# Decoder layer: softmax denominators folded into the exponent, with a credit-based filler schedule, earlier context loads and reworked weight buffering

A Trainium2 kernel in Tile, reviewed for correctness before it was run.

## The reference

~~~python
import numpy as np
import jax
import jax.numpy as jnp
def _softmax(x, axis=-1):
    return jax.nn.softmax(x, axis=axis)
def _gelu(x):
    return jax.nn.gelu(x, approximate=True)
def _silu(x):
    return jax.nn.silu(x)
def _sigmoid(x):
    return jax.nn.sigmoid(x)
def _layernorm(x, axis=-1, eps=1e-05):
    m = jnp.mean(x, axis=axis, keepdims=True)
    v = jnp.var(x, axis=axis, keepdims=True)
    return (x - m) / jnp.sqrt(v + eps)
def _scatter_add(tgt, idx, src, axis=0):
    return tgt.at[idx].add(src)
def _segment_sum(src, seg, n):
    return jax.ops.segment_sum(src, seg, n)
kernel_name = 'mk_decoder_preln_d1_seqx_r4_af1ab0'
def setup_inputs(seed: int=0):
    np.random.seed(seed)
    _w = jnp.asarray
    def _rec_inputs():
        import jax
        import jax.numpy as jnp
        _rk = jax.random.key(seed)
        x = -0.000125 + 0.9999 * jax.random.normal(jax.random.fold_in(_rk, 1), (2, 512, 1024), jnp.float32)
        _lenS = 512 - jax.random.randint(jax.random.fold_in(_rk, 7), (2,), 0, max(1, 512 // 4) + 1, jnp.int32)
        _lenS2 = 1024 - jax.random.randint(jax.random.fold_in(_rk, 8), (2,), 0, max(1, 1024 // 4) + 1, jnp.int32)
        _ctx_4096P = jax.random.normal(jax.random.fold_in(_rk, 11), (2, 16, 1024), jnp.float32)
        _ctx_4096c = jax.random.dirichlet(jax.random.fold_in(_rk, 511), 0.3 * jnp.ones((16,), jnp.float32), (2, 1024))
        _ctx_4096t = jnp.einsum('bsk,bkd->bsd', _ctx_4096c, _ctx_4096P)
        _ctx_4096t = _ctx_4096t * jax.lax.rsqrt(jnp.mean(jnp.square(_ctx_4096t)) + 1e-12) * 0.953939
        ctx_4096 = -5.72187e-05 + 0.999849 * (_ctx_4096t + 0.3 * jax.random.normal(jax.random.fold_in(_rk, 611), (2, 1024, 1024), jnp.float32))
        return (x, ctx_4096)
    x, ctx_4096 = _rec_inputs()
    def _L0_attn_setup():
        import jax, jax.numpy as jnp
        import numpy as np
        import math
        D_MODEL = 1024
        NUM_HEADS = 32
        NUM_KV_HEADS = 8
        HEAD_DIM = D_MODEL // NUM_HEADS
        GROUP = NUM_HEADS // NUM_KV_HEADS
        SEQ_LEN = 512
        BATCH = 2
        ROPE_THETA = 10000.0
        def apply_rope(x, start_pos=0):
            b, h, s, hd = x.shape
            inv_freq = 1.0 / ROPE_THETA ** (jnp.arange(0, hd, 2, dtype=jnp.float32) / hd)
            pos = jnp.arange(start_pos, start_pos + s, dtype=jnp.float32)
            ang = pos[:, None] * inv_freq[None, :]
            cos = jnp.cos(ang).astype(x.dtype)
            sin = jnp.sin(ang).astype(x.dtype)
            xr = x[..., 0::2]
            xi = x[..., 1::2]
            out_r = xr * cos - xi * sin
            out_i = xr * sin + xi * cos
            return jnp.stack([out_r, out_i], axis=-1).reshape(b, h, s, hd)
        key = jax.random.key(seed)
        ks = jax.random.split(key, 5)
        qkv_dim = HEAD_DIM * (NUM_HEADS + 2 * NUM_KV_HEADS)
        scale = 1.0 / math.sqrt(D_MODEL)
        return {'x': jax.random.normal(ks[0], (BATCH, SEQ_LEN, D_MODEL), jnp.float32), 'w_qkv': jax.random.normal(ks[1], (qkv_dim, D_MODEL), jnp.float32) * scale, 'b_qkv': jax.random.normal(ks[2], (qkv_dim,), jnp.float32) * 0.01, 'w_o': jax.random.normal(ks[3], (D_MODEL, D_MODEL), jnp.float32) * scale, 'b_o': jax.random.normal(ks[4], (D_MODEL,), jnp.float32) * 0.01}
    _L0_attn_all = _L0_attn_setup()
    _L0_attn_in = {k: v for k, v in _L0_attn_all.items() if k in ('w_qkv', 'b_qkv', 'w_o', 'b_o')}
    del _L0_attn_all
    def _L0_xattn_setup():
        import jax, jax.numpy as jnp
        import numpy as np
        QMIN = 0.0
        QMAX = 255.0
        def fake_quant(x, scale, zp):
            s = scale.reshape(())
            z = zp.reshape(())
            q = jnp.clip(jnp.round(x / s + z), QMIN, QMAX)
            return (q - z) * s
        key = jax.random.key(seed)
        k1, k2 = jax.random.split(key)
        B, M, K, N = (4, 512, 1024, 1024)
        x1 = jax.random.normal(k1, (B, M, K), dtype=jnp.float32)
        x2 = jax.random.normal(k2, (B, K, N), dtype=jnp.float32)
        x1_scale = jnp.full((1,), 8.0 / 255.0, dtype=jnp.float32)
        x1_zp = jnp.full((1,), 128.0, dtype=jnp.float32)
        x2_scale = jnp.full((1,), 8.0 / 255.0, dtype=jnp.float32)
        x2_zp = jnp.full((1,), 128.0, dtype=jnp.float32)
        return {'x1': x1, 'x2': x2, 'x1_scale': x1_scale, 'x1_zp': x1_zp, 'x2_scale': x2_scale, 'x2_zp': x2_zp}
    _L0_xattn_all = _L0_xattn_setup()
    _L0_xattn_in = {k: v for k, v in _L0_xattn_all.items() if k in ('x1_scale', 'x1_zp', 'x2_scale', 'x2_zp')}
    del _L0_xattn_all
    def _L0_ffn_setup():
        import jax, jax.numpy as jnp
        import numpy as np
        import math
        B, S, IN, OUT = (4, 512, 1024, 1024)
        E, R, K = (8, 64, 128)
        SCALE = 64.0 / 64.0
        MULTIPLIER = 1.0
        key = jax.random.key(seed)
        ks = jax.random.split(key, 6)
        return {'x': jax.random.normal(ks[0], (B, S, IN), jnp.float32), 'W_org': jax.random.normal(ks[1], (OUT, IN), jnp.float32) * 0.02, 'lora_down': jax.random.normal(ks[2], (E, IN, R), jnp.float32) * 0.02, 'lora_up': jax.random.normal(ks[3], (E, R, OUT), jnp.float32) * 0.02, 'lora_keys': jax.random.normal(ks[4], (E, K), jnp.float32), 'Wq': jax.random.normal(ks[5], (K, IN), jnp.float32) * 0.02}
    _L0_ffn_all = _L0_ffn_setup()
    _L0_ffn_in = {k: v for k, v in _L0_ffn_all.items() if k in ('W_org', 'lora_down', 'lora_up', 'lora_keys', 'Wq')}
    del _L0_ffn_all
    return {'x': x, 'ctx_4096': ctx_4096, 'L0_attn_w_qkv': _L0_attn_in['w_qkv'], 'L0_attn_b_qkv': _L0_attn_in['b_qkv'], 'L0_attn_w_o': _L0_attn_in['w_o'], 'L0_attn_b_o': _L0_attn_in['b_o'], 'L0_xattn_x1_scale': _L0_xattn_in['x1_scale'], 'L0_xattn_x1_zp': _L0_xattn_in['x1_zp'], 'L0_xattn_x2_scale': _L0_xattn_in['x2_scale'], 'L0_xattn_x2_zp': _L0_xattn_in['x2_zp'], 'L0_ffn_W_org': _L0_ffn_in['W_org'], 'L0_ffn_lora_down': _L0_ffn_in['lora_down'], 'L0_ffn_lora_up': _L0_ffn_in['lora_up'], 'L0_ffn_lora_keys': _L0_ffn_in['lora_keys'], 'L0_ffn_Wq': _L0_ffn_in['Wq']}
def reference(x, ctx_4096, L0_attn_w_qkv, L0_attn_b_qkv, L0_attn_w_o, L0_attn_b_o, L0_xattn_x1_scale, L0_xattn_x1_zp, L0_xattn_x2_scale, L0_xattn_x2_zp, L0_ffn_W_org, L0_ffn_lora_down, L0_ffn_lora_up, L0_ffn_lora_keys, L0_ffn_Wq):
    import jax
    import jax.numpy as jnp
    def _L0_attn_ref(x, w_qkv, b_qkv, w_o, b_o):
        import jax, jax.numpy as jnp
        import numpy as np
        import math
        D_MODEL = 1024
        NUM_HEADS = 32
        NUM_KV_HEADS = 8
        HEAD_DIM = D_MODEL // NUM_HEADS
        GROUP = NUM_HEADS // NUM_KV_HEADS
        SEQ_LEN = 512
        BATCH = 2
        ROPE_THETA = 10000.0
        def apply_rope(x, start_pos=0):
            b, h, s, hd = x.shape
            inv_freq = 1.0 / ROPE_THETA ** (jnp.arange(0, hd, 2, dtype=jnp.float32) / hd)
            pos = jnp.arange(start_pos, start_pos + s, dtype=jnp.float32)
            ang = pos[:, None] * inv_freq[None, :]
            cos = jnp.cos(ang).astype(x.dtype)
            sin = jnp.sin(ang).astype(x.dtype)
            xr = x[..., 0::2]
            xi = x[..., 1::2]
            out_r = xr * cos - xi * sin
            out_i = xr * sin + xi * cos
            return jnp.stack([out_r, out_i], axis=-1).reshape(b, h, s, hd)
        bs, seq_len, d_model = x.shape
        qkv = x @ w_qkv.T + b_qkv
        q_dim = NUM_HEADS * HEAD_DIM
        kv_dim = NUM_KV_HEADS * HEAD_DIM
        q, k, v = jnp.split(qkv, [q_dim, q_dim + kv_dim], axis=-1)
        q = q.reshape(bs, seq_len, NUM_HEADS, HEAD_DIM).transpose(0, 2, 1, 3)
        k = k.reshape(bs, seq_len, NUM_KV_HEADS, HEAD_DIM).transpose(0, 2, 1, 3)
        v = v.reshape(bs, seq_len, NUM_KV_HEADS, HEAD_DIM).transpose(0, 2, 1, 3)
        q = apply_rope(q, 0)
        k = apply_rope(k, 0)
        k = jnp.repeat(k, GROUP, axis=1)
        v = jnp.repeat(v, GROUP, axis=1)
        scores = jnp.einsum('bhqd,bhkd->bhqk', q, k) / math.sqrt(HEAD_DIM)
        causal = jnp.tril(jnp.ones((seq_len, seq_len), dtype=bool))
        scores = jnp.where(causal[None, None, :, :], scores, jnp.float32(-1e+20))
        attn = jax.nn.softmax(scores, axis=-1)
        out = jnp.einsum('bhqk,bhkd->bhqd', attn, v)
        out = out.transpose(0, 2, 1, 3).reshape(bs, seq_len, d_model)
        return out @ w_o.T + b_o
    def _L0_xattn_ref(x1, x2, x1_scale, x1_zp, x2_scale, x2_zp):
        import jax, jax.numpy as jnp
        import numpy as np
        QMIN = 0.0
        QMAX = 255.0
        def fake_quant(x, scale, zp):
            s = scale.reshape(())
            z = zp.reshape(())
            q = jnp.clip(jnp.round(x / s + z), QMIN, QMAX)
            return (q - z) * s
        q1 = fake_quant(x1, x1_scale, x1_zp)
        q2 = fake_quant(x2, x2_scale, x2_zp)
        return jnp.matmul(q1, q2)
    def _L0_ffn_ref(x, W_org, lora_down, lora_up, lora_keys, Wq):
        import jax, jax.numpy as jnp
        import numpy as np
        import math
        B, S, IN, OUT = (4, 512, 1024, 1024)
        E, R, K = (8, 64, 128)
        SCALE = 64.0 / 64.0
        MULTIPLIER = 1.0
        base = jnp.einsum('bsi,oi->bso', x, W_org)
        q = jnp.einsum('bi,ki->bk', x.mean(axis=1), Wq)
        scores = jnp.einsum('bk,ek->be', q, lora_keys) / math.sqrt(K)
        coeffs = jax.nn.softmax(scores, axis=-1)
        h = jnp.einsum('bsi,eir->bser', x, lora_down)
        delta = jnp.einsum('be,bser,ero->bso', coeffs, h, lora_up)
        return base + delta * (SCALE * MULTIPLIER)
    x = x + _L0_attn_ref(_layernorm(x, axis=-1), L0_attn_w_qkv, L0_attn_b_qkv, L0_attn_w_o, L0_attn_b_o)
    x = x + _L0_xattn_ref(_layernorm(x, axis=-1), ctx_4096, L0_xattn_x1_scale, L0_xattn_x1_zp, L0_xattn_x2_scale, L0_xattn_x2_zp)
    x = x + _L0_ffn_ref(_layernorm(x, axis=-1), L0_ffn_W_org, L0_ffn_lora_down, L0_ffn_lora_up, L0_ffn_lora_keys, L0_ffn_Wq)
    return x
_drawn_inputs = setup_inputs
def setup_inputs(seed=0):
    import zlib
    import numpy as np
    out = dict(_drawn_inputs(seed))
    spreads = {}
    factors = {'L0_attn_b_qkv': 3.943,
     'L0_attn_b_o': 4.196,
     'L0_ffn_lora_down': 8.0,
     'L0_ffn_lora_up': 8.0,
     'L0_ffn_lora_keys': 8.0,
     'L0_ffn_Wq': 8.0}
    for name, (base, spread) in spreads.items():
        noise = np.random.default_rng([zlib.crc32(name.encode()), seed]).standard_normal(out[name].shape)
        drawn = base * np.exp(spread * noise) if base else spread * noise
        out[name] = jnp.asarray(drawn.astype(out[name].dtype))
    for name, factor in factors.items():
        out[name] = (out[name] * factor).astype(out[name].dtype)
    return out
~~~

## The kernel before

This version read memory that it had not written, or went out of bounds:

~~~text
RuntimeError: Attempt to read data for sbuf tensor oT0_734 (id: 115) accessed memory that's uninitialized
~~~

~~~python
import math
from contextlib import ExitStack
import concourse.bass as bass
import concourse.tile as tile
from concourse import mybir
from concourse.masks import make_identity
from concourse._compat import with_exitstack
F32 = mybir.dt.float32
BF16 = mybir.dt.bfloat16
AF = mybir.ActivationFunctionType
ALU = mybir.AluOpType
AX = mybir.AxisListType
P = 128
B, S, D = 2, 512, 1024
NH, NKV, HD = 32, 8, 32
CTX = 1024
E, R = 8, 64
KD = 128
NT = S // P
NK = D // P
NC = NH * HD // P
KV = NKV * HD
EPS = 1e-5
QMIN, QMAX = 0.0, 255.0
ROUND = 1.5 * 2.0**23
MASKED = -1e20
BIG = 3.0e38
HALF = 128.0
RING = 12
FILL_S = (1.7, 2.2, 2.7, 3.2)
FILL_T = (2.3, 1.9, 1.4, 0.9)
@with_exitstack
def kernel_body(
    ctx: ExitStack,
    tc: tile.TileContext,
    x: bass.AP,
    cx: bass.AP,
    wqT: bass.AP,
    wkvT: bass.AP,
    bqk: bass.AP,
    bv: bass.AP,
    woT: bass.AP,
    bo: bass.AP,
    qp: bass.AP,
    worgT: bass.AP,
    down: bass.AP,
    up: bass.AP,
    keysT: bass.AP,
    wqfT: bass.AP,
    cos: bass.AP,
    sin: bass.AP,
    out: bass.AP,
):
    nc = tc.nc
    ctx.enter_context(tc.manual_schedule(engines={mybir.EngineType.PE}))
    stack = ctx.enter_context(ExitStack())
    pool = lambda name, bufs, on=stack, **kw: on.enter_context(tc.tile_pool(name=name, bufs=bufs, **kw))
    PSUM = bass.MemoryType.PSUM
    const = pool("const", 1)
    ring = pool("ring", RING)
    act = pool("act", 3)
    xres = pool("xres", 1)
    xnp = pool("xn", 2)
    small = pool("small", 2)
    ps_mm = pool("ps_mm", 2, space=PSUM)
    attn = ExitStack()
    kvp = pool("kv", 2, attn)
    qtp = pool("qt", 8, attn)
    rope = pool("rope", 2, attn)
    ptp = pool("pt", 1, attn)
    ps_sc = pool("ps_sc", 1, attn, space=PSUM)
    ps_pv = pool("ps_pv", 1, attn, space=PSUM)
    def constant(shape, name, dtype=F32):
        return const.tile(shape, dtype, tag=name, name=name)
    def load_x(dst, i):
        nc.sync.dma_start(dst, x[i * P : (i + 1) * P, :])
    xt = [xres.tile([P, D], F32, tag=f"x{t}", name=f"x0_{t}") for t in range(NT)]
    for t in range(NT):
        load_x(xt[t], t)
    bqk_sb = constant([P, NC + 2], "bqk_sb")
    nc.scalar.dma_start(bqk_sb, bqk)
    bv_sb = constant([P, KV], "bv_sb")
    nc.scalar.dma_start(bv_sb, bv.broadcast_to([P, KV]))
    cos_sb = constant([P, S], "cos_sb")
    nc.scalar.dma_start(cos_sb, cos)
    sin_sb = constant([P, S], "sin_sb")
    nc.scalar.dma_start(sin_sb, sin)
    qp_sb = constant([P, 4], "qp_sb")
    nc.scalar.dma_start(qp_sb, qp.broadcast_to([P, 4]))
    keys_sb = constant([P, E], "keys_sb")
    nc.scalar.dma_start(keys_sb, keysT)
    ident = constant([P, P], "ident")
    make_identity(nc, ident)
    identb = constant([P, P], "identb", BF16)
    nc.vector.tensor_copy(identb, ident)
    ones = constant([P, P], "ones")
    nc.gpsimd.memset(ones, 1.0)
    onesb = constant([P, P], "onesb", BF16)
    nc.gpsimd.memset(onesb, 1.0)
    power = constant([P, 1], "power")
    nc.gpsimd.memset(power, -0.5)
    mask = constant([P, S], "mask", BF16)
    nc.gpsimd.memset(mask, 0.0)
    nc.gpsimd.affine_select(
        out=mask[:, S - P :],
        in_=mask[:, S - P :],
        compare_op=ALU.is_ge,
        fill=MASKED,
        base=0,
        pattern=[[-1, P]],
        channel_multiplier=1,
    )
    terms = []
    for i in range(2):
        m = constant([P, NT, 4, 32], f"terms{i}", BF16)
        nc.gpsimd.memset(m, 0.0)
        terms.append(m)
    inv_s = constant([P, 2], "inv_s")
    nc.vector.reciprocal(inv_s[:, 0:1], qp_sb[:, 0:1])
    nc.vector.reciprocal(inv_s[:, 1:2], qp_sb[:, 2:3])
    z_off = constant([P, 2], "z_off")
    for w in range(2):
        nc.vector.tensor_scalar(
            z_off[:, w : w + 1], qp_sb[:, 2 * w + 1 : 2 * w + 2], -1.0, HALF, ALU.mult, ALU.add
        )
    s12 = constant([P, 1], "s12")
    nc.vector.tensor_tensor(s12, qp_sb[:, 0:1], qp_sb[:, 2:3], ALU.mult)
    zs = constant([P, 2], "zs")
    nc.vector.tensor_scalar(zs, z_off, s12, None, ALU.mult)
    zz = constant([P, 1], "zz")
    nc.vector.tensor_scalar(zz, z_off[:, 0:1], zs[:, 1:2], float(CTX), ALU.mult, ALU.mult)
    def load_tiles(src, name, cols, per, width):
        rows = src.shape[0]
        tiles = []
        for j in range(rows // P // per):
            w = ring.tile([P, per, width], F32, tag="w", name=f"{name}{j}")
            nc.sync.dma_start(
                w, src[j * per * P : (j + 1) * per * P, cols].rearrange("(c p) n -> p c n", p=P)
            )
            tiles.append(w)
        return lambda k: tiles[k // per][:, k % per, :]
    def load_rows(src, name):
        n = src.shape[1]
        return load_tiles(src, name, slice(0, n), 1024 // n, n)
    turn = [0]
    def evacuate(dst, src):
        turn[0] ^= 1
        if turn[0]:
            nc.scalar.copy(dst, src)
        else:
            nc.vector.tensor_copy(dst, src)
    def moments(src, name):
        st = small.tile([P, 2, 6], F32, tag="bnst", name=f"st_{name}")
        for h in range(2):
            nc.vector.bn_stats(st[:, h, :], src[:, h * 512 : (h + 1) * 512])
        mv = small.tile([P, 2], F32, tag="mv", name=f"mv_{name}")
        nc.vector.bn_aggr(mv, st.rearrange("p a b -> p (a b)"))
        rstd = small.tile([P, 1], F32, tag="rstd", name=f"rstd_{name}")
        nc.vector.tensor_scalar(rstd, mv[:, 1:2], EPS, None, ALU.add)
        nc.gpsimd.tensor_tensor(rstd, rstd, power, ALU.pow)
        return mv[:, 0:1], rstd
    def layernorm(dst, src, name):
        mean, rstd = moments(src, name)
        nc.vector.tensor_scalar(dst, src, mean, rstd, ALU.subtract, ALU.mult)
    def transpose_f32(dst, t, src, name):
        for g in range(NK // 4):
            ps = ps_mm.tile([P, 4, P], F32, tag="mm", name=f"tr_{name}_{g}")
            for j in range(4):
                k = 4 * g + j
                nc.tensor.transpose(ps[:, j, :], src[:, k * P : (k + 1) * P], ident)
                yield 0.11
            evacuate(dst[:, 4 * g : 4 * g + 4, t * P : (t + 1) * P], ps)
    queue = []
    done = set()
    def step():
        key, gen = queue[0]
        try:
            return next(gen)
        except StopIteration:
            queue.pop(0)
            done.add(key)
            return 0.0
    def fill(us):
        while queue and us > 0:
            us -= step()
    def need(key):
        while key not in done:
            step()
    swap = [i ^ 1 for i in range(32)]
    xT, kTs, vs, qTs = {}, {}, {}, {}
    def rotate(dst, ps, bias_col, name):
        raw = rope.tile([P, S], F32, tag="raw", name=f"raw_{name}")
        nc.scalar.activation(raw, ps, AF.Identity, bias=bqk_sb[:, bias_col : bias_col + 1])
        sh = rope.tile([P, S], F32, tag="sh", name=f"sh_{name}", bufs=1)
        nc.vector.stream_shuffle(sh, raw, swap)
        nc.gpsimd.tensor_tensor(raw, raw, cos_sb, ALU.mult)
        nc.vector.tensor_tensor(sh, sh, sin_sb, ALU.mult)
        nc.vector.tensor_tensor(dst, raw, sh, ALU.add)
    def g_project(dst, b, w, bias_col, name):
        ps = ps_mm.tile([P, S], F32, tag="mm", name=f"pj_{name}")
        for k in range(NK):
            nc.tensor.matmul(ps, w(k), xT[b][:, k, :], start=(k == 0), stop=(k == NK - 1))
            yield 0.86
        rotate(dst, ps, bias_col, name)
    def g_k(b):
        kTs[b] = kvp.tile([P, 2, S], F32, tag="kT", name=f"kT{b}")
        for c in range(2):
            yield from g_project(kTs[b][:, c, :], b, wk[c], NC + c, f"k{b}_{c}")
    def g_q(b, c):
        qTs[b, c] = qtp.tile([P, S], F32, tag="qT", name=f"qT{b}_{c}")
        yield from g_project(qTs[b, c], b, wq[c], c, f"q{b}_{c}")
    def g_v(b, tiles=range(NT)):
        if b not in vs:
            vs[b] = kvp.tile([P, NT, KV], F32, tag="v", name=f"v{b}")
        for t in tiles:
            ps = ps_mm.tile([P, KV], F32, tag="mm", name=f"v_{b}_{t}")
            for k in range(NK):
                nc.tensor.matmul(
                    ps, xT[b][:, k, t * P : (t + 1) * P], wv(k), start=(k == 0), stop=(k == NK - 1)
                )
                yield 0.43
            nc.vector.tensor_tensor(vs[b][:, t, :], ps, bv_sb, ALU.add)
    wvs = load_tiles(wkvT, "wv", slice(KV, 2 * KV), 4, KV)
    wv = wvs
    wk = [load_tiles(wkvT, f"wk{c}_", slice(c * P, (c + 1) * P), NK, P) for c in range(2)]
    wq = [load_tiles(wqT, f"wq{c}_", slice(c * P, (c + 1) * P), NK, P) for c in range(NC)]
    def load_bo(on, name):
        t = on.tile([P, D], F32, tag="xn" if on is xnp else "w", name=name)
        nc.scalar.dma_start(t, bo.broadcast_to([P, D]))
        return t
    bo_sb = load_bo(ring, "bo0")
    xT[0] = act.tile([P, NK, S], F32, tag="act", name="xT0")
    for t in range(NT):
        xn = xnp.tile([P, D], F32, tag="xn", name=f"xn_a{t}")
        layernorm(xn, xt[t], f"a{t}")
        for _ in transpose_f32(xT[0], t, xn, f"a{t}"):
            pass
        nc.gpsimd.tensor_tensor(xt[t], xt[t], bo_sb, ALU.add)
        for _ in g_v(0, [t]):
            pass
    for g in (g_k(0), g_q(0, 0), g_q(0, 1)):
        for _ in g:
            pass
    def g_x1():
        xT[1] = act.tile([P, NK, S], F32, tag="act", name="xT1")
        ready = []
        for t in range(NT + 1):
            if t < NT:
                xn = xnp.tile([P, D], F32, tag="xn", name=f"xn_a{NT + t}")
                load_x(xn, NT + t)
                layernorm(xn, xn, f"a{NT + t}")
                ready.append(xn)
            if t:
                yield from transpose_f32(xT[1], t - 1, ready[t - 1], f"a{NT + t - 1}")
    scale = 1.0 / math.sqrt(HD)
    negm, mT, pts, pvs, dens, oT = {}, {}, {}, {}, {}, {}
    def row(s):
        return slice(32 * s, 32 * s + 32)
    def scores(g, t):
        b, c = divmod(g, NC)
        klen = (t + 1) * P
        if g not in negm:
            negm[g] = small.tile([P, NT, 4], F32, tag="negm", name=f"negm{g}")
        sc = ps_sc.tile([P, 4, S], F32, tag="sc", name=f"sc{g}_{t}")
        for s in range(4):
            nc.tensor.matmul(
                sc[:, s, :klen],
                qTs[b, c][row(s), t * P : (t + 1) * P],
                kTs[b][row(s), c // 4, :klen],
                start=True,
                stop=True,
            )
        junk = small.tile([P, S], BF16, tag="junk", name=f"junk{g}_{t}", bufs=1)
        for s in range(4):
            nc.vector.tensor_tensor_reduce(
                out=junk[:, :klen],
                in0=sc[:, s, :klen],
                in1=mask[:, S - klen :],
                scale=-1.0,
                scalar=BIG,
                op0=ALU.add,
                op1=ALU.min,
                accum_out=negm[g][:, t, s : s + 1],
            )
    def split(g):
        m = terms[g % 2]
        rest = small.tile([P, NT, 4], F32, tag="rest", name=f"rest{g}")
        nc.gpsimd.tensor_copy(m[:, :, :, 0], negm[g])
        nc.gpsimd.tensor_tensor(rest, negm[g], m[:, :, :, 0], ALU.subtract)
        nc.gpsimd.tensor_copy(m[:, :, :, 1], rest)
        nc.gpsimd.tensor_tensor(m[:, :, :, 2], rest, m[:, :, :, 1], ALU.subtract)
    def turn_terms(g):
        ps = ps_mm.tile([P, NT, P], BF16, tag="mm", name=f"tm{g}")
        for t in range(NT):
            nc.tensor.transpose(
                ps[:, t, :], terms[g % 2][:, t, :, :].rearrange("p a b -> p (a b)"), identb
            )
        mT[g] = small.tile([P, S], BF16, tag="mT", name=f"mT{g}")
        nc.scalar.copy(mT[g], ps.rearrange("p a b -> p (a b)"))
    def weights(g, kb):
        b, c = divmod(g, NC)
        n = S - kb * P
        sc = ps_sc.tile([P, 4, S], F32, tag="sc", name=f"st{g}_{kb}")
        for s in range(4):
            nc.tensor.matmul(
                sc[:, s, :n],
                kTs[b][row(s), c // 4, kb * P : (kb + 1) * P],
                qTs[b, c][row(s), kb * P :],
                start=True,
                stop=False,
            )
        for s in range(4):
            nc.tensor.matmul(
                sc[:, s, :n],
                onesb[32 * s : 32 * s + 3, :],
                mT[g][32 * s : 32 * s + 3, kb * P :],
                start=False,
                stop=True,
            )
        pt = ptp.tile([P, 4, n], F32, tag=f"pt{kb}", name=f"pt{g}_{kb}")
        nc.scalar.activation(pt, sc[:, :, :n], AF.Exp, scale=scale)
        nc.gpsimd.affine_select(
            out=pt[:, :, :P],
            in_=pt[:, :, :P],
            compare_op=ALU.is_ge,
            fill=0.0,
            base=0,
            pattern=[[0, 4], [1, P]],
            channel_multiplier=-1,
        )
        pts[g, kb] = pt
    def attend(g, kb):
        b, c = divmod(g, NC)
        if kb == 0:
            pvs[g] = ps_pv.tile([P, S], F32, tag="pv", name=f"pv{g}")
            dens[g] = ps_pv.tile([P, S], F32, tag="den", name=f"den{g}")
        pt = pts.pop((g, kb))
        for dst, own in ((dens[g], False), (pvs[g], True)):
            for s in range(4):
                h = 4 * (c // 4) + s
                nc.tensor.matmul(
                    dst[row(s), kb * P :],
                    vs[b][:, kb, h * HD : (h + 1) * HD] if own else ones[:, :HD],
                    pt[:, s, :],
                    start=(kb == 0),
                    stop=(kb == NT - 1),
                )
    def normalise(g):
        b, c = divmod(g, NC)
        if c == 0:
            oT[b] = act.tile([P, NC, S], F32, tag="act", name=f"oT{b}")
        turned = small.tile([P, S // 32, 32], F32, tag="turned", name=f"turned{g}", bufs=1)
        nc.vector.transpose(turned.rearrange("p a b -> p (a b)"), dens[g])
        inv = small.tile([P, S // 32], F32, tag="inv", name=f"inv{g}")
        nc.vector.reciprocal(inv, turned[:, :, 0])
        nc.vector.transpose(turned, inv.unsqueeze(2).broadcast_to([P, S // 32, 32]))
        nc.vector.tensor_tensor(
            oT[b][:, c, :], pvs[g], turned.rearrange("p a b -> p (a b)"), ALU.mult
        )
    q1T, x3T, q2, corr, xs, hs = {}, {}, {}, {}, {}, {}
    row_sum = {}
    def load_ctx(b, tiles):
        q2[b] = [t[:, c, :] for t in tiles for c in range(t.shape[1])]
        for k in range(CTX // P):
            raw = xnp.tile([P, D], F32, tag="xn", name=f"ctx{b}_{k}")
            nc.sync.dma_start(raw, cx[b][k * P : (k + 1) * P, :])
            nc.scalar.activation(raw, raw, AF.Identity, bias=qp_sb[:, 3:4], scale=inv_s[:, 1:2])
            nc.gpsimd.tensor_scalar(raw, raw, QMIN, QMAX, ALU.max, ALU.min)
            nc.vector.tensor_scalar(
                q2[b][k], raw, ROUND, ROUND + HALF, ALU.add, ALU.subtract
            )
    def g_columns(b):
        corr[b] = const.tile([P, D], F32, tag="corr", name=f"corr{b}")
        for h in range(2):
            cols = slice(h * 512, (h + 1) * 512)
            ps = ps_mm.tile([P, 512], F32, tag="mm", name=f"cs{b}_{h}")
            for k in range(CTX // P):
                nc.tensor.matmul(
                    ps, onesb, q2[b][k][:, cols], start=(k == 0), stop=(k == CTX // P - 1)
                )
                yield 0.22
            nc.scalar.activation(corr[b][:, cols], ps, AF.Identity, scale=zs[:, 0:1])
    def g_tokens(b, t, h, terms_, name, how):
        cols = slice(h * 512, (h + 1) * 512)
        ps = ps_mm.tile([P, 512], F32, tag="mm", name=f"{name}{b}_{t}_{h}")
        for k, (l, r) in enumerate(terms_):
            nc.tensor.matmul(
                ps, l[:, t * P : (t + 1) * P], r[:, cols], start=(k == 0), stop=(k == len(terms_) - 1)
            )
            yield 0.22 if how == "ctx" else 0.86
        xh = xs[b][t][:, cols]
        if how == "ctx":
            nc.vector.scalar_tensor_tensor(xh, ps, s12, xh, ALU.mult, ALU.add)
        else:
            nc.vector.tensor_tensor(xh, xh, ps, ALU.add)
    a1 = {}
    def quantize_rows(b, t):
        name = f"b{b}_{t}"
        xi = xs[b][t]
        mean, rstd = moments(xi, name)
        nc.vector.tensor_scalar(rstd, rstd, inv_s[:, 0:1], None, ALU.mult)
        off = small.tile([P, 1], F32, tag="off", name=f"off_{name}")
        nc.vector.scalar_tensor_tensor(off, mean, rstd, qp_sb[:, 1:2], ALU.mult, ALU.subtract)
        nc.vector.tensor_scalar(off, off, -1.0, None, ALU.mult)
        xn = xnp.tile([P, D], F32, tag="xn", name=f"xn_{name}")
        nc.vector.tensor_scalar(xn, xi, rstd, off, ALU.mult, ALU.add)
        nc.vector.tensor_scalar(xn, xn, QMIN, QMAX, ALU.max, ALU.min)
        a = small.tile([P, D], BF16, tag="a1", name=f"a1_{name}")
        nc.vector.tensor_scalar(a, xn, ROUND, ROUND + HALF, ALU.add, ALU.subtract)
        a1[b, t] = a
        total = small.tile([P, 1], F32, tag="total", name=f"total_{name}")
        nc.scalar.activation(xn, a, AF.Copy, accum_out=total)
        nc.vector.tensor_scalar(total, total, zs[:, 1:2], zz, ALU.mult, ALU.add)
        nc.vector.scalar_tensor_tensor(xi, xi, total, corr[b], ALU.add, ALU.add)
    def g_turn_a(b, t):
        if b not in q1T:
            q1T[b] = act.tile([P, NK, S], BF16, tag="act", name=f"q1T{b}")
        ps = ps_mm.tile([P, NK, P], BF16, tag="mm", name=f"ta{b}_{t}")
        for k in range(NK):
            nc.tensor.transpose(ps[:, k, :], a1[b, t][:, k * P : (k + 1) * P], identb)
            yield 0.06
        evacuate(q1T[b][:, :, t * P : (t + 1) * P], ps)
    x3 = {}
    def norm_rows(b, t):
        xn = xnp.tile([P, D], F32, tag="xn", name=f"xn_c{b}_{t}")
        layernorm(xn, xs[b][t], f"c{b}_{t}")
        x3[b, t] = xn
    xsums = {}
    def g_turn_x(b, t):
        if b not in x3T:
            x3T[b] = act.tile([P, NK, S], F32, tag="act", name=f"x3T{b}")
            xsums[b] = small.tile([P, NT, NK], F32, tag="xsums", name=f"xsums{b}")
        yield from transpose_f32(x3T[b], t, x3.pop((b, t)), f"c{b}_{t}")
        nc.vector.tensor_reduce(
            xsums[b][:, t, :], x3T[b][:, :, t * P : (t + 1) * P], AX.X, ALU.add
        )
    coefs = {}
    NE = E * R // P
    kscale = 1.0 / (S * math.sqrt(KD))
    def g_route(b):
        xsum = small.tile([P, NK], F32, tag="xsum", name=f"xsum{b}")
        nc.vector.tensor_reduce(xsum, xsums[b].rearrange("p t k -> p k t"), AX.X, ALU.add)
        psq = ps_mm.tile([P, 1], F32, tag="mm", name=f"psq{b}")
        for k in range(NK):
            nc.tensor.matmul(
                psq, wqf_sb[:, k, :], xsum[:, k : k + 1], start=(k == 0), stop=(k == NK - 1)
            )
            yield 0.25
        qcol = small.tile([P, 1], F32, tag="qcol", name=f"qcol{b}")
        nc.vector.tensor_copy(qcol, psq)
        qrep = small.tile([P, P], F32, tag="qrep", name=f"qrep{b}", bufs=1)
        nc.vector.tensor_scalar(qrep, ones, qcol, None, ALU.mult)
        coefs[b] = qrep
    def g_route2(b):
        pss = ps_mm.tile([P, E], F32, tag="mm", name=f"pss{b}")
        nc.tensor.matmul(pss, coefs[b], keys_sb, start=True, stop=True)
        yield 0.3
        rmax = small.tile([P, 1], F32, tag="rmax", name=f"rmax{b}")
        nc.vector.tensor_reduce(rmax, pss, AX.X, ALU.max)
        nc.vector.tensor_scalar(rmax, rmax, -kscale, None, ALU.mult)
        ex = small.tile([P, E], F32, tag="ex", name=f"ex{b}")
        rden = small.tile([P, 1], F32, tag="rden", name=f"rden{b}")
        nc.scalar.activation(ex, pss, AF.Exp, bias=rmax, scale=kscale, accum_out=rden)
        nc.vector.reciprocal(rden, rden)
        coef = small.tile([P, NE], F32, tag="coef", name=f"coef{b}")
        pairs = ex.rearrange("p (j e) -> p j e", e=2)
        for e in range(2):
            half = slice(e * R, (e + 1) * R)
            nc.vector.tensor_scalar(
                coef[half, :], pairs[half, :, e], rden[half, :], None, ALU.mult
            )
        coefs[b] = coef
    def g_hidden(b, j, wdown):
        if j % 2 == 0:
            hs[b, j // 2] = ring.tile([P, 2, S], F32, tag="w", name=f"hs{b}_{j // 2}")
        ps = ps_mm.tile([P, S], F32, tag="mm", name=f"h{b}_{j}")
        for k in range(NK):
            nc.tensor.matmul(
                ps,
                wdown(k)[:, j * P : (j + 1) * P],
                x3T[b][:, k, :],
                start=(k == 0),
                stop=(k == NK - 1),
            )
            yield 0.86
        nc.scalar.activation(hs[b, j // 2][:, j % 2, :], ps, AF.Copy, scale=coefs[b][:, j : j + 1])
    def g_post(b, wo):
        i0 = b * NT
        def W(t, h):
            return g_tokens(b, t, h, [(oT[b][:, k, :], wo(k)) for k in range(NC)], "wo", "")
        def C(t, h):
            return g_tokens(
                b, t, h, [(q1T[b][:, k, :], q2[b][k]) for k in range(NK)], "ct", "ctx"
            )
        def B_(t, h):
            return g_tokens(b, t, h, [(x3T[b][:, k, :], worg(k)) for k in range(NK)], "wb", "")
        def U(t, h):
            return g_tokens(
                b, t, h, [(hs[b, j // 2][:, j % 2, :], wup(j)) for j in range(NE)], "up", ""
            )
        yield from g_columns(b)
        for t in range(NT):
            yield from W(t, 0)
            yield from W(t, 1)
            quantize_rows(b, t)
            if t:
                yield from g_turn_a(b, t - 1)
        worg = load_rows(worgT, f"worg{b}_")
        wdown = load_rows(down, f"down{b}_")
        for t in range(NT):
            if t == NT - 1:
                yield from g_turn_a(b, t)
            yield from C(t, 0)
            yield from C(t, 1)
            norm_rows(b, t)
            if t > 1:
                yield from g_turn_x(b, t - 2)
        for t in range(NT):
            if t < 2:
                yield from g_turn_x(b, t + 2)
            yield from B_(t, 0)
            yield from B_(t, 1)
            if t == 1:
                yield from g_route(b)
        yield from g_route2(b)
        wup = load_rows(up, f"up{b}_")
        for j in range(NE):
            yield from g_hidden(b, j, wdown)
        for t in range(NT):
            for h in range(2):
                yield from U(t, h)
            nc.sync.dma_start(out[(i0 + t) * P : (i0 + t + 1) * P, :], xs[b][t])
    wqf_sb = constant([P, NK, KD], "wqf_sb")
    queue += [(("q", 2), g_q(0, 2)), ("x1", g_x1()), (("q", 3), g_q(0, 3)), ("v1", g_v(1)), ("k1", g_k(1))]
    queue += [(("q", c), g_q(0, c)) for c in range(4, NC)]
    queue += [(("q", NC + c), g_q(1, c)) for c in range(NC)]
    done.update({("q", 0), ("q", 1)})
    def g_first():
        nc.sync.dma_start(wqf_sb, wqfT.rearrange("(c p) n -> p c n", p=P))
        wo = load_rows(woT, "wo0_")
        load_ctx(0, [ring.tile([P, 2, D], BF16, tag="w", name=f"q2_0_{i}") for i in range(4)])
        xs[0] = xt
        yield from g_post(0, wo)
    queue.append(("post0", g_first()))
    last = B * NC
    for g in range(last + 1):
        for j in range(NT):
            t = NT - 1 - j
            if g < last:
                if j == 0:
                    need(("q", min(g + 1, last - 1)))
                scores(g, t)
            if j == 0 and g:
                attend_last = g >= 2
                if attend_last:
                    attend(g - 2, NT - 1)
                    normalise(g - 2)
                fill(FILL_S[t] / 2)
                turn_terms(g - 1)
                fill(FILL_S[t] / 2)
            else:
                fill(FILL_S[t])
            if g:
                weights(g - 1, j)
                if j:
                    attend(g - 1, j - 1)
                fill(FILL_T[j])
        if g < last:
            split(g)
    attend(last - 1, NT - 1)
    normalise(last - 1)
    attn.close()
    tail = pool("tail", 13)
    xs[1] = []
    bo_sb = load_bo(xnp, "bo1")
    for t in range(NT):
        xi = tail.tile([P, D], F32, tag="w", name=f"x1_{t}")
        load_x(xi, NT + t)
        nc.gpsimd.tensor_tensor(xi, xi, bo_sb, ALU.add)
        xs[1].append(xi)
    tiles = []
    for k in range(NC):
        w = tail.tile([P, D], F32, tag="w", name=f"wo1_{k}")
        nc.sync.dma_start(w, woT[k * P : (k + 1) * P, :])
        tiles.append(w)
    load_ctx(1, [act.tile([P, CTX // P, D], BF16, tag="act", name="q2_1")])
    queue.append(("post1", g_post(1, lambda k: tiles[k])))
    need("post1")
_OUTS = [((B * S, D), "float32")]
def _layout(i):
    import numpy as np
    f32 = np.float32
    w, bias = np.asarray(i["L0_attn_w_qkv"]), np.asarray(i["L0_attn_b_qkv"])
    heads = [4 * (4 * (c // 4) + s) + c % 4 for c in range(NC) for s in range(4)]
    perm = np.concatenate([np.arange(h * HD, (h + 1) * HD) for h in heads])
    qd = NH * HD
    inv_freq = 1.0 / np.power(f32(10000.0), np.arange(0, HD, 2, dtype=f32) / f32(HD))
    ang = np.arange(S, dtype=f32)[None, :] * inv_freq.astype(f32)[:, None]
    cos = np.tile(np.repeat(np.cos(ang), 2, axis=0), (P // HD, 1))
    sign = np.tile(np.array([-1.0, 1.0], f32), P // 2)[:, None]
    sin = np.tile(np.repeat(np.sin(ang), 2, axis=0), (P // HD, 1)) * sign
    qk_bias = np.concatenate([bias[:qd][perm], bias[qd : qd + KV]])
    given = {
        "x": np.asarray(i["x"]).reshape(B * S, D),
        "ctx": np.asarray(i["ctx_4096"]),
        "wqT": w[:qd][perm].T,
        "wkvT": w[qd:].T,
        "bqk": qk_bias.reshape(NC + 2, P).T,
        "bv": bias[qd + KV :].reshape(1, KV),
        "woT": np.asarray(i["L0_attn_w_o"]).T[perm],
        "bo": np.asarray(i["L0_attn_b_o"]).reshape(1, D),
        "qp": np.concatenate(
            [np.asarray(i[f"L0_xattn_{n}"]).reshape(1) for n in ("x1_scale", "x1_zp", "x2_scale", "x2_zp")]
        ).reshape(1, 4),
        "worgT": np.asarray(i["L0_ffn_W_org"]).T,
        "down": np.asarray(i["L0_ffn_lora_down"]).transpose(1, 0, 2).reshape(D, E * R),
        "up": np.asarray(i["L0_ffn_lora_up"]).reshape(E * R, D),
        "keysT": np.asarray(i["L0_ffn_lora_keys"]).T,
        "wqfT": np.asarray(i["L0_ffn_Wq"]).T,
        "cos": cos.astype(f32),
        "sin": sin.astype(f32),
    }
    return {f"in_{n}_dram": np.ascontiguousarray(a) for n, a in given.items()}
def kernel(**inputs):
    import numpy as _np
    import concourse.bacc as _bacc
    import concourse.tile as _tile
    from concourse import mybir as _mybir
    from concourse.bass_utils import run_bass_kernel_spmd as _run
    nc = _bacc.Bacc("TRN2", target_bir_lowering=False, num_devices=1)
    arrays = _layout(inputs)
    args = []
    for name, a in arrays.items():
        args.append(nc.dram_tensor(name, a.shape, _mybir.dt.from_np(a.dtype), kind="ExternalInput").ap())
    for i, (shape, dtype) in enumerate(_OUTS):
        dt = _mybir.dt.from_np(_np.dtype(dtype))
        args.append(nc.dram_tensor(f"out_{i}_dram", shape, dt, kind="ExternalOutput").ap())
    with _tile.TileContext(nc) as tc:
        kernel_body(tc, *args)
    r = _run(nc, [arrays], core_ids=[0])
    return r.results[0]["out_0_dram"].reshape(B, S, D)
~~~

## The change

The change takes the softmax denominator off the PE. Each score row is exponentiated once on ScalarE for its sum, and `negm - ln(sum)` is fed through the bf16 terms, so the transposed weights arrive already normalised and `attend` only evacuates. The freed PSUM bank gives `ps_mm` a third buffer. Filler work is paced by a running credit, and `post0` is held until batch 0's attention output is complete. Context quantisation and weight loads are spread over the loop, and `wqf` moves from a constant into the weight ring.

~~~diff
--- before.py
+++ after.py
@@ -26,10 +26,12 @@
 MASKED = -1e20
 BIG = 3.0e38
 HALF = 128.0
 RING = 12
-FILL_S = (1.7, 2.2, 2.7, 3.2)
-FILL_T = (2.3, 1.9, 1.4, 0.9)
+SLOT_S = (1.3, 1.9, 2.5, 3.1)
+SLOT_T = (2.2, 0.7, 0.5, 0.2)
+FILL_1 = 131.0
+FILL_2 = 165.0
 @with_exitstack
 def kernel_body(
     ctx: ExitStack,
     tc: tile.TileContext,
@@ -61,14 +63,15 @@
     act = pool("act", 3)
     xres = pool("xres", 1)
     xnp = pool("xn", 2)
     small = pool("small", 2)
-    ps_mm = pool("ps_mm", 2, space=PSUM)
+    ps_mm = pool("ps_mm", 3, space=PSUM)
     attn = ExitStack()
     kvp = pool("kv", 2, attn)
     qtp = pool("qt", 8, attn)
     rope = pool("rope", 2, attn)
     ptp = pool("pt", 1, attn)
+    msp = pool("ms", 3, attn)
     ps_sc = pool("ps_sc", 1, attn, space=PSUM)
     ps_pv = pool("ps_pv", 1, attn, space=PSUM)
     def constant(shape, name, dtype=F32):
         return const.tile(shape, dtype, tag=name, name=name)
@@ -171,19 +174,21 @@
                 yield 0.11
             evacuate(dst[:, 4 * g : 4 * g + 4, t * P : (t + 1) * P], ps)
     queue = []
     done = set()
+    held = {"post0"}
+    credit = [0.0]
     def step():
         key, gen = queue[0]
         try:
-            return next(gen)
+            credit[0] -= next(gen)
         except StopIteration:
             queue.pop(0)
             done.add(key)
-            return 0.0
     def fill(us):
-        while queue and us > 0:
-            us -= step()
+        credit[0] += us
+        while queue and credit[0] > 0 and queue[0][0] not in held:
+            step()
     def need(key):
         while key not in done:
             step()
     swap = [i ^ 1 for i in range(32)]
@@ -252,16 +257,17 @@
                 ready.append(xn)
             if t:
                 yield from transpose_f32(xT[1], t - 1, ready[t - 1], f"a{NT + t - 1}")
     scale = 1.0 / math.sqrt(HD)
-    negm, mT, pts, pvs, dens, oT = {}, {}, {}, {}, {}, {}
+    negm, sums, mT, pts, pvs, oT = {}, {}, {}, {}, {}, {}
     def row(s):
         return slice(32 * s, 32 * s + 32)
     def scores(g, t):
         b, c = divmod(g, NC)
         klen = (t + 1) * P
         if g not in negm:
             negm[g] = small.tile([P, NT, 4], F32, tag="negm", name=f"negm{g}")
+            sums[g] = small.tile([P, NT, 4], F32, tag="sums", name=f"sums{g}")
         sc = ps_sc.tile([P, 4, S], F32, tag="sc", name=f"sc{g}_{t}")
         for s in range(4):
             nc.tensor.matmul(
                 sc[:, s, :klen],
@@ -269,25 +275,37 @@
                 kTs[b][row(s), c // 4, :klen],
                 start=True,
                 stop=True,
             )
-        junk = small.tile([P, S], BF16, tag="junk", name=f"junk{g}_{t}", bufs=1)
         for s in range(4):
+            ms = msp.tile([P, S], F32, tag="ms", name=f"ms{g}_{t}_{s}")
+            least = negm[g][:, t, s : s + 1]
             nc.vector.tensor_tensor_reduce(
-                out=junk[:, :klen],
+                out=ms[:, :klen],
                 in0=sc[:, s, :klen],
                 in1=mask[:, S - klen :],
-                scale=-1.0,
+                scale=-scale,
                 scalar=BIG,
                 op0=ALU.add,
                 op1=ALU.min,
-                accum_out=negm[g][:, t, s : s + 1],
+                accum_out=least,
+            )
+            nc.scalar.activation(
+                ms[:, :klen],
+                ms[:, :klen],
+                AF.Exp,
+                bias=least,
+                scale=-1.0,
+                accum_out=sums[g][:, t, s : s + 1],
             )
     def split(g):
         m = terms[g % 2]
         rest = small.tile([P, NT, 4], F32, tag="rest", name=f"rest{g}")
-        nc.gpsimd.tensor_copy(m[:, :, :, 0], negm[g])
-        nc.gpsimd.tensor_tensor(rest, negm[g], m[:, :, :, 0], ALU.subtract)
+        nc.scalar.activation(rest, sums[g], AF.Ln)
+        nc.gpsimd.tensor_tensor(rest, negm[g], rest, ALU.subtract)
+        nc.gpsimd.tensor_scalar(rest, rest, 1.0 / scale, None, ALU.mult)
+        nc.gpsimd.tensor_copy(m[:, :, :, 0], rest)
+        nc.gpsimd.tensor_tensor(rest, rest, m[:, :, :, 0], ALU.subtract)
         nc.gpsimd.tensor_copy(m[:, :, :, 1], rest)
         nc.gpsimd.tensor_tensor(m[:, :, :, 2], rest, m[:, :, :, 1], ALU.subtract)
     def turn_terms(g):
         ps = ps_mm.tile([P, NT, P], BF16, tag="mm", name=f"tm{g}")
@@ -332,52 +350,39 @@
     def attend(g, kb):
         b, c = divmod(g, NC)
         if kb == 0:
             pvs[g] = ps_pv.tile([P, S], F32, tag="pv", name=f"pv{g}")
-            dens[g] = ps_pv.tile([P, S], F32, tag="den", name=f"den{g}")
         pt = pts.pop((g, kb))
-        for dst, own in ((dens[g], False), (pvs[g], True)):
-            for s in range(4):
-                h = 4 * (c // 4) + s
-                nc.tensor.matmul(
-                    dst[row(s), kb * P :],
-                    vs[b][:, kb, h * HD : (h + 1) * HD] if own else ones[:, :HD],
-                    pt[:, s, :],
-                    start=(kb == 0),
-                    stop=(kb == NT - 1),
-                )
-    def normalise(g):
-        b, c = divmod(g, NC)
-        if c == 0:
-            oT[b] = act.tile([P, NC, S], F32, tag="act", name=f"oT{b}")
-        turned = small.tile([P, S // 32, 32], F32, tag="turned", name=f"turned{g}", bufs=1)
-        nc.vector.transpose(turned.rearrange("p a b -> p (a b)"), dens[g])
-        inv = small.tile([P, S // 32], F32, tag="inv", name=f"inv{g}")
-        nc.vector.reciprocal(inv, turned[:, :, 0])
-        nc.vector.transpose(turned, inv.unsqueeze(2).broadcast_to([P, S // 32, 32]))
-        nc.vector.tensor_tensor(
-            oT[b][:, c, :], pvs[g], turned.rearrange("p a b -> p (a b)"), ALU.mult
-        )
+        for s in range(4):
+            h = 4 * (c // 4) + s
+            nc.tensor.matmul(
+                pvs[g][row(s), kb * P :],
+                vs[b][:, kb, h * HD : (h + 1) * HD],
+                pt[:, s, :],
+                start=(kb == 0),
+                stop=(kb == NT - 1),
+            )
+        if kb == NT - 1:
+            if c == 0:
+                oT[b] = act.tile([P, NC, S], F32, tag="act", name=f"oT{b}")
+            evacuate(oT[b][:, c, :], pvs.pop(g))
     q1T, x3T, q2, corr, xs, hs = {}, {}, {}, {}, {}, {}
     row_sum = {}
-    def load_ctx(b, tiles):
-        q2[b] = [t[:, c, :] for t in tiles for c in range(t.shape[1])]
-        for k in range(CTX // P):
-            raw = xnp.tile([P, D], F32, tag="xn", name=f"ctx{b}_{k}")
-            nc.sync.dma_start(raw, cx[b][k * P : (k + 1) * P, :])
-            nc.scalar.activation(raw, raw, AF.Identity, bias=qp_sb[:, 3:4], scale=inv_s[:, 1:2])
-            nc.gpsimd.tensor_scalar(raw, raw, QMIN, QMAX, ALU.max, ALU.min)
-            nc.vector.tensor_scalar(
-                q2[b][k], raw, ROUND, ROUND + HALF, ALU.add, ALU.subtract
-            )
+    def load_ctx(b, k, dst):
+        q2[b, k] = dst
+        raw = xnp.tile([P, D], F32, tag="xn", name=f"ctx{b}_{k}")
+        nc.sync.dma_start(raw, cx[b][k * P : (k + 1) * P, :])
+        nc.scalar.activation(raw, raw, AF.Identity, bias=qp_sb[:, 3:4], scale=inv_s[:, 1:2])
+        nc.gpsimd.tensor_scalar(raw, raw, QMIN, QMAX, ALU.max, ALU.min)
+        nc.vector.tensor_scalar(dst, raw, ROUND, ROUND + HALF, ALU.add, ALU.subtract)
     def g_columns(b):
         corr[b] = const.tile([P, D], F32, tag="corr", name=f"corr{b}")
         for h in range(2):
             cols = slice(h * 512, (h + 1) * 512)
             ps = ps_mm.tile([P, 512], F32, tag="mm", name=f"cs{b}_{h}")
             for k in range(CTX // P):
                 nc.tensor.matmul(
-                    ps, onesb, q2[b][k][:, cols], start=(k == 0), stop=(k == CTX // P - 1)
+                    ps, onesb, q2[b, k][:, cols], start=(k == 0), stop=(k == CTX // P - 1)
                 )
                 yield 0.22
             nc.scalar.activation(corr[b][:, cols], ps, AF.Identity, scale=zs[:, 0:1])
     def g_tokens(b, t, h, terms_, name, how):
@@ -436,15 +441,15 @@
         )
     coefs = {}
     NE = E * R // P
     kscale = 1.0 / (S * math.sqrt(KD))
-    def g_route(b):
+    def g_route(b, wqf):
         xsum = small.tile([P, NK], F32, tag="xsum", name=f"xsum{b}")
         nc.vector.tensor_reduce(xsum, xsums[b].rearrange("p t k -> p k t"), AX.X, ALU.add)
         psq = ps_mm.tile([P, 1], F32, tag="mm", name=f"psq{b}")
         for k in range(NK):
             nc.tensor.matmul(
-                psq, wqf_sb[:, k, :], xsum[:, k : k + 1], start=(k == 0), stop=(k == NK - 1)
+                psq, wqf(k), xsum[:, k : k + 1], start=(k == 0), stop=(k == NK - 1)
             )
             yield 0.25
         qcol = small.tile([P, 1], F32, tag="qcol", name=f"qcol{b}")
         nc.vector.tensor_copy(qcol, psq)
@@ -483,15 +488,15 @@
                 stop=(k == NK - 1),
             )
             yield 0.86
         nc.scalar.activation(hs[b, j // 2][:, j % 2, :], ps, AF.Copy, scale=coefs[b][:, j : j + 1])
-    def g_post(b, wo):
+    def g_post(b, wo, prefetch):
         i0 = b * NT
         def W(t, h):
             return g_tokens(b, t, h, [(oT[b][:, k, :], wo(k)) for k in range(NC)], "wo", "")
         def C(t, h):
             return g_tokens(
-                b, t, h, [(q1T[b][:, k, :], q2[b][k]) for k in range(NK)], "ct", "ctx"
+                b, t, h, [(q1T[b][:, k, :], q2[b, k]) for k in range(NK)], "ct", "ctx"
             )
         def B_(t, h):
             return g_tokens(b, t, h, [(x3T[b][:, k, :], worg(k)) for k in range(NK)], "wb", "")
         def U(t, h):
@@ -506,8 +511,9 @@
             if t:
                 yield from g_turn_a(b, t - 1)
         worg = load_rows(worgT, f"worg{b}_")
         wdown = load_rows(down, f"down{b}_")
+        wqf = load_rows(wqfT, f"wqf{b}_")
         for t in range(NT):
             if t == NT - 1:
                 yield from g_turn_a(b, t)
             yield from C(t, 0)
@@ -517,59 +523,76 @@
                 yield from g_turn_x(b, t - 2)
         for t in range(NT):
             if t < 2:
                 yield from g_turn_x(b, t + 2)
+            prefetch()
             yield from B_(t, 0)
+            prefetch()
             yield from B_(t, 1)
             if t == 1:
-                yield from g_route(b)
+                yield from g_route(b, wqf)
         yield from g_route2(b)
         wup = load_rows(up, f"up{b}_")
         for j in range(NE):
             yield from g_hidden(b, j, wdown)
         for t in range(NT):
             for h in range(2):
                 yield from U(t, h)
             nc.sync.dma_start(out[(i0 + t) * P : (i0 + t + 1) * P, :], xs[b][t])
-    wqf_sb = constant([P, NK, KD], "wqf_sb")
-    queue += [(("q", 2), g_q(0, 2)), ("x1", g_x1()), (("q", 3), g_q(0, 3)), ("v1", g_v(1)), ("k1", g_k(1))]
+    queue += [(("q", 2), g_q(0, 2)), ("x1", g_x1()), (("q", 3), g_q(0, 3))]
+    queue += [("v1", g_v(1)), ("k1", g_k(1))]
     queue += [(("q", c), g_q(0, c)) for c in range(4, NC)]
     queue += [(("q", NC + c), g_q(1, c)) for c in range(NC)]
     done.update({("q", 0), ("q", 1)})
-    def g_first():
-        nc.sync.dma_start(wqf_sb, wqfT.rearrange("(c p) n -> p c n", p=P))
-        wo = load_rows(woT, "wo0_")
-        load_ctx(0, [ring.tile([P, 2, D], BF16, tag="w", name=f"q2_0_{i}") for i in range(4)])
-        xs[0] = xt
-        yield from g_post(0, wo)
-    queue.append(("post0", g_first()))
+    q2_0 = {}
+    later = {}
+    def ctx0(k):
+        if k % 2 == 0:
+            q2_0[k // 2] = ring.tile([P, 2, D], BF16, tag="w", name=f"q2_0_{k // 2}")
+        load_ctx(0, k, q2_0[k // 2][:, k % 2, :])
+    def ctx1():
+        if "q2" not in later:
+            later["q2"] = act.tile([P, CTX // P, D], BF16, tag="act", name="q2_1")
+            later["k"] = 0
+        k = later["k"]
+        load_ctx(1, k, later["q2"][:, k, :])
+        later["k"] = k + 1
     last = B * NC
+    first = sum(SLOT_S) + NC * (sum(SLOT_S) + sum(SLOT_T)) + SLOT_S[-1]
+    second = NC * (sum(SLOT_S) + sum(SLOT_T)) - 2 * SLOT_S[-1]
+    rate = FILL_1 / first
     for g in range(last + 1):
         for j in range(NT):
             t = NT - 1 - j
             if g < last:
                 if j == 0:
                     need(("q", min(g + 1, last - 1)))
                 scores(g, t)
             if j == 0 and g:
-                attend_last = g >= 2
-                if attend_last:
+                if g >= 2:
                     attend(g - 2, NT - 1)
-                    normalise(g - 2)
-                fill(FILL_S[t] / 2)
+                fill(rate * SLOT_S[t] / 2)
                 turn_terms(g - 1)
-                fill(FILL_S[t] / 2)
+                if g == NC + 1:
+                    held.clear()
+                    rate = FILL_2 / second
+                fill(rate * SLOT_S[t] / 2)
             else:
-                fill(FILL_S[t])
+                fill(rate * SLOT_S[t])
             if g:
                 weights(g - 1, j)
                 if j:
                     attend(g - 1, j - 1)
-                fill(FILL_T[j])
+                fill(rate * SLOT_T[j])
+            if NC - 4 <= g < NC and j % 2:
+                ctx0(2 * (g - NC + 4) + j // 2)
         if g < last:
             split(g)
+        if g == NC - 1:
+            wo0 = load_rows(woT, "wo0_")
+            xs[0] = xt
+            queue.append(("post0", g_post(0, wo0, ctx1)))
     attend(last - 1, NT - 1)
-    normalise(last - 1)
     attn.close()
     tail = pool("tail", 13)
     xs[1] = []
     bo_sb = load_bo(xnp, "bo1")
@@ -582,10 +605,9 @@
     for k in range(NC):
         w = tail.tile([P, D], F32, tag="w", name=f"wo1_{k}")
         nc.sync.dma_start(w, woT[k * P : (k + 1) * P, :])
         tiles.append(w)
-    load_ctx(1, [act.tile([P, CTX // P, D], BF16, tag="act", name="q2_1")])
-    queue.append(("post1", g_post(1, lambda k: tiles[k])))
+    queue.append(("post1", g_post(1, lambda k: tiles[k], lambda: None)))
     need("post1")
 _OUTS = [((B * S, D), "float32")]
 def _layout(i):
     import numpy as np
~~~

## The check

The check is the build for the chip, then a run in the instruction-level simulator with its race detector on. The run must end, and the outputs must be finite and agree with the reference within bounds. The ways it can end:

A. it passes
B. a data race: two accesses to the same memory (SBUF, PSUM or DRAM) that nothing orders, a PSUM bank conflict among them
C. a semaphore race: a wait that different increments can meet, or an increment or clear that is not ordered with a wait and can change what the wait sees
D. deadlock or hang: instructions wait on each other for ever, whether the build finds the cycle, the simulator stops, or the run times out
E. NaN or inf turns up in an output or on the way
F. wrong values: finite, but they differ from the reference by more than the check allows
G. a read of memory that was never written or still holds another tile's data, or an access out of bounds
H. the build refuses the kernel: no space, an operand or instruction that the hardware rules do not allow, or a check of the builder such as low-precision accumulation
I. the chip stops the program with an error

## The review, before the run

**The earlier uninitialised read.** `oT[0]` chunk 7 is written by `attend(7, NT - 1)`, which runs at g = 9, j = 0. `held.clear()` stands after that call, and `fill` refuses a held head. `need` steps past holds, but in the `g` loop it only asks for q keys, and all of those are queued before `post0`. Closed.

**PSUM.** `ps_mm` takes 3 banks, `sc` 4 and `pv` 1, which makes 8. The single `pv` is evacuated at j = 0, before `attend(g - 1, 0)` at j = 1 needs it again. Safe.

**SBUF.** About 7 KiB goes (`wqf_sb` 4, `turned` 2, `junk` 1) and 6 KiB comes (`ms`, three buffers). The total shrinks. `tail` needs 52 KiB, and the attention pools free about 64. Safe.

**`act`, 3 slots.** First writes run xT0, xT1, oT0, oT1 (g = 10), q1T0, x3T0, q2_1. q1T0 comes about 31 work units into `post0`, after g = 10 begins at about 21. x3T0 follows the last W, which frees oT0. q2_1 follows the last C, which frees q1T0. Safe.

**`qT`, 8 slots.** q_n needs q_(n-8), which is released by `weights` at g = n-7. q15 finishes near the start of g = 9, and q7 is released in g = 8. Safe.

**Numerics.** `accum_out=least` is -scale·max. The exponential gives exp(scale·s - scale·max). `split` forms (negm - ln sum)/scale, which `weights` multiplies by scale again. Masked entries give exp(-1.8e19) = 0. Three bf16 terms carry the value. Sound.

**The weight ring, `RING = 12`, tag "w".** Every tile is 4 KiB and takes one slot.
- Start: wv 2, wk 2 and wq 8 make 12. `bo0` waits for wv, which g_v(1) frees.
- Next: `q2_0` 4 and `wo0` 8 make 12. wv, wk and `bo0` free the slots for `q2_0`. wq0 to wq7 free those for `wo0` as q8 to q15 finish, all ahead of `post0` on PE. Fits exactly.
- FFN stage, emitted after the W loop:
  - `worg = load_rows(worgT, ...)` has n = 1024 and per = 1, so 8 tiles.
  - `wdown = load_rows(down, ...)` has n = 512 and per = 2, so 4 tiles.
  - `wqf = load_rows(wqfT, ...)` has n = 128 and per = 8, so 1 tile.
  - The total is 13 tiles for 12 slots.

The eight worg tiles take wo0's slots, and the four wdown tiles take q2_0's slots after C(3, 1). `wqf` is written last and must wait for a release. The only candidates are worg and wdown.

Each `worg(k)` is read by every `B_(t, h)`, so it is released only after B_(3, 1). wdown is released only after `g_hidden`.

But `if t == 1: yield from g_route(b, wqf)` puts the matmuls that read `wqf` before B_(2, 0). `tc.manual_schedule(engines={mybir.EngineType.PE})` keeps PE in written order. So `g_route` waits for the wqf DMA, the DMA waits for a worg slot, and that slot waits for B_(3, 1), which is behind `g_route` on PE. This is a cycle.

No other buffer relieves it. `bo0` and `q2_0` are already gone by then, and `up` and `hs` come later. Tiles of one tag are first written in code order, so `wqf` cannot overtake wdown for a slot. Batch 1 repeats the same count. Before the change `wqf_sb` was a constant, and worg plus wdown made exactly 12.

Least trust: the `wqf` load in `g_post`, with `RING` left at 12. The slot allocator should find this at build time, before any value is computed.

A 3%, B 1%, C 1%, D 90%, E 1%, F 1%, G 1%, H 2%, I 0%.

Forecast: D.

## The result

The version deadlocked.

~~~text
DeadlockException: Deadlock detected!
Tile wqf0_0_2764 (needed by I-2765, InstDMACopy from kernel.py::140) is waiting for a slot of tag 'w' of pool 'ring' (bufs=12); all of that tag's slots are held by down0_0_2756, down0_1_2758, down0_2_2760, down0_3_2762, worg0_0_2740, worg0_1_2742, worg0_2_2744, worg0_3_2746, worg0_4_2748, worg0_5_2750, worg0_6_2752, worg0_7_2754.
If the tiles on a line above must be live at the same time, raise bufs= for their tag or give some of them another tag.
  line 660, in kernel: with _tile.TileContext(nc) as tc:
~~~

## The repair

A later version passed the same check. Against the failing version:

~~~diff
--- before.py
+++ after.py
@@ -511,8 +511,8 @@
             if t:
                 yield from g_turn_a(b, t - 1)
         worg = load_rows(worgT, f"worg{b}_")
+        wqf = load_rows(wqfT, f"wqf{b}_")
         wdown = load_rows(down, f"down{b}_")
-        wqf = load_rows(wqfT, f"wqf{b}_")
         for t in range(NT):
             if t == NT - 1:
                 yield from g_turn_a(b, t)
~~~

## Why

**The count.** Every tile of tag `w` in `ring` takes one slot, and `RING = 12`. In `g_post`, after the W loop, the failing version writes three loads:
- `worg = load_rows(worgT, ...)`: 1024 rows, n = 1024, per = 1, so 8 tiles.
- `wdown = load_rows(down, ...)`: 1024 rows, n = 512, per = 2, so 4 tiles.
- `wqf = load_rows(wqfT, ...)`: 1024 rows, n = 128, per = 8, so 1 tile.

That is 13 tiles for 12 slots. Before the change, `wqf_sb` was a constant outside the ring, and the 8 and 4 fitted exactly.

**Who gets the slots.** Tiles of one tag are first written in code order. The eight `worg` tiles take the slots of `wo0`, whose last reader is W(3, 1). The four `down` tiles take the slots of `q2_0`, whose last reader is C(3, 1). `wqf` comes last and finds nothing free.

**The cycle, in code order.** The wqf load comes first. Then comes its only reader, `g_route`, in the trip t = 1 of the B_ loop. Then come B_(2, 0) to B_(3, 1), and every B_ reads all eight `worg` tiles. Last comes `g_hidden`, the only reader of `wdown`.

So the wqf load waits for a holder whose last reader stands after `g_route`. `g_route` waits for the wqf load. `tc.manual_schedule(engines={mybir.EngineType.PE})` keeps the matmuls in written order, so B_(2, 0) and `g_hidden` cannot go ahead of `g_route`. No slot is ever released.

The message shows this state exactly. `wqf0_0_2764` waits for tag 'w' with bufs=12, and the twelve holders are `down0_0` to `down0_3` and `worg0_0` to `worg0_7`.

**The repair.** It moves one line: the wqf load now stands between `worg` and `wdown`. There are still 13 tiles and 12 slots, so something still has to wait. By the count:
- `worg` takes the eight slots of `wo0`.
- `wqf` takes one of the four slots of `q2_0`, released in C(3, 1), well before `g_route`.
- The first three `down` tiles take the other three.
- The fourth `down` tile waits. `wqf` gives up its slot after the last `psq` matmul in `g_route`, and the first reader of that `down` tile is in `g_hidden`, after B_(3, 1).

The waiter now waits for work that precedes its own reader on PE, so there is no cycle. After B_(3, 1) the eight `worg` slots come free for `wup` (4 tiles) and `hs` (2 tiles).

This cures the fault. The same check ran on the whole kernel, both batches, and passed. The repair has no other lines. The rewritten softmax, the credit schedule, `held`, the context prefetch and the third `ps_mm` buffer are unchanged and had no part in the deadlock.

**Not settled.** The build stopped in batch 0. That batch 1 would have stopped at the same place follows from the same code but is not run. Raising `bufs=` to 13, one of the two steps the tool names, would also remove this wait by the count; it is not run, and whether SBUF has room for it is not shown. What the later load of the last `down` tile costs in time is not shown.

## On a chip

As it stands nothing reaches a chip, because the exception is raised while the kernel is built. If such an order of waits were emitted, PE would stop at `g_route` and never reach the matmuls that free a slot; that rests on the code, and the Trainium skill's page "Debugging Trainium Hangs" names an unsatisfiable set of dependencies or semaphore waits as a cause of hangs.

## The review in hindsight

The review was right in letter and cause. The step that decided it was the tile count per load, 8 + 4 + 1 against `RING = 12`, followed by the question of which holder is released before the waiter's reader. It placed `g_route` ahead of B_(2, 0) through `if t == 1: yield from g_route(b, wqf)`, and used the fixed PE order to close the cycle. The twelve holders in the message are the twelve it counted.

It also marked the other areas as safe: PSUM banks, SBUF space, the `act` and `qT` slots, the hold on `post0`, and the numerics. The repair leaves all of them unchanged and the later version passes, which supports those verdicts.

## What to carry to other kernels

When a buffer moves from its own allocation into a shared ring, count the tiles that are live together again, load by load, against `bufs`. If the count is over, find each tile written after the slots are full, its first reader, and the last reader of each holder. When these readers all run on one engine kept in written order, the wait ends only if some holder's last reader comes before the waiter's first reader. One tile too many need not be fatal: loading `wqf`, which is released first, ahead of `down`, which is used last, was enough here, with the ring size unchanged.
